# A change to a kernel

A Trainium2 kernel in raw Bass. Each change is traced through the code before it is run; then its result is given, and at the end why.

## The inputs

From the reference program:

~~~python
kernel_name = 'mk_cond_resid_d4_seqx_r4_0da226'
~~~

The reference program's inputs, by name, type and shape:

~~~text
x: float32 [2, 1024, 256]
cond_64: float32 [2, 64]
fside_16xSxS_0: float32 [16, 1024, 1024]
mask_BxS_bf1: bool [2, 1024]
mask_BxS_bk0: bool [2, 1024]
L0_cond_g_norm: float32 [256]
L0_cond_Wq: float32 [256, 1024]
L0_cond_Wkv: float32 [256, 128]
L0_cond_q_scale: float32 [64]
L0_cond_k_scale: float32 [64]
L0_cond_null_attn_bias: float32 [16]
L0_cond_w0: float32 [1, 256]
L0_cond_b0: float32 [256]
L0_cond_g0: float32 [256]
L0_cond_w1: float32 [256, 256]
L0_cond_b1: float32 [256]
L0_cond_g1: float32 [256]
L0_cond_w2: float32 [256, 16]
L0_cond_b2: float32 [16]
L0_cond_Wout: float32 [1024, 256]
L0_cond_g_out: float32 [256]
L1_cond_g_in: float32 [256]
L1_cond_null_attn_bias: float32 [16]
L1_cond_Wq: float32 [256, 1024]
L1_cond_Wkv: float32 [256, 128]
L1_cond_Wo: float32 [1024, 256]
L1_cond_g_out: float32 [256]
L2_cond_wt: float32 [8, 256]
L2_cond_wg: float32 [8, 64]
L2_cond_w_gate: float32 [8, 256, 128]
L2_cond_w_up: float32 [8, 256, 128]
L2_cond_w_down: float32 [8, 128, 256]
L2_cond_sw_gate: float32 [256, 256]
L2_cond_sw_up: float32 [256, 256]
L2_cond_sw_down: float32 [256, 256]
L3_cond_wt: float32 [8, 256]
L3_cond_wg: float32 [8, 64]
L3_cond_w_gate: float32 [8, 256, 128]
L3_cond_w_up: float32 [8, 256, 128]
L3_cond_w_down: float32 [8, 128, 256]
L3_cond_sw_gate: float32 [256, 256]
L3_cond_sw_up: float32 [256, 256]
L3_cond_sw_down: float32 [256, 256]
~~~

## The kernel

This version passes the check below. Parts that the changes do not touch are left out, as marked.

~~~python
import concourse.bass as bass
from concourse import mybir
from contextlib import ExitStack
F32 = mybir.dt.float32
F16 = mybir.dt.float16
I32 = mybir.dt.int32
U8 = mybir.dt.uint8
ALU = mybir.AluOpType
ACT = mybir.ActivationFunctionType
AX = mybir.AxisListType.X
P = 128
B, S, D = 2, 1024, 256
H, DH = 16, 64
INNER = H * DH
TILES = S // P
KC = D // P
HU = 4
HG = H // HU
UNITS = HG * B
STEPS = 2 * TILES
UW = HU * DH
E, M = 8, 128
SM = 256
G = 64
CHUNK = 4
CHUNKS = B * TILES // CHUNK
EB = E + SM // M
WS = 256.0
BIG = 60000.0
NEG = -1.0e30
EPS = 1e-5
TAB = S + P
class Plan:
    def __init__(self):
        self.steps = STEPS * UNITS * HU
        self.groups = []
        self.first_group = []
        for n in range(self.steps):
            self.first_group.append(len(self.groups))
            nk = self.tile(n) + 1
            for j in range(0, nk, 4):
                self.groups.append((n, j, min(4, nk - j)))
        self.first_group.append(len(self.groups))
    def tile(self, n):
        return (n // (UNITS * HU)) % TILES
    def layer(self, n):
        return n // (UNITS * HU * TILES)
    def unit(self, n):
        return n // HU
    def of(self, n):
        return range(self.first_group[n], self.first_group[n + 1])
    def at(self, n):
        return list(self.of(n)) if 0 <= n < self.steps else []
    def groups_done(self, n):
        return self.first_group[n + 1]
def model(nc, a, out):
    plan = Plan()
    N = plan.steps
    ctx = ExitStack()
    with ctx:
        def sb(name, shape, dt=F32):
            return ctx.enter_context(nc.sbuf_tensor(name, shape, dt))
        def pb(name, shape):
            return ctx.enter_context(nc.psum_tensor(name, shape, F32))
        def sem(name):
            return ctx.enter_context(nc.semaphore(name))
        table = nc.dram_tensor("rel_table", (H, P, TAB + P), F32).ap()
# ... lines 68 to 106 left out
        ot_hi = sb("ot_hi", [P, UW], F16)
        ot_lo = sb("ot_lo", [P, UW], F16)
# ... lines 109 to 163 left out
        def moe_view(layer, hl, off, n):
            base = 2 * off_base[off]
            size = off_size[off]
            return moe_h[layer][:, base + hl * size: base + hl * size + n]
        sizes = {"gate": 2048, "up": 2048, "down": 2048, "sgate": 512, "sup": 512, "sdown": 512}
        off_base, off_size, at = {}, {}, 0
        for name, size in sizes.items():
            off_base[name], off_size[name] = at, size
            at += size
        sc = [pb(f"sc{i}", [P, S]) for i in range(2)]
        tp = [pb(f"tp{i}", [P, 512]) for i in range(2)]
        op = pb("op", [P, 512])
        aux = pb("aux", [P, 512])
        def free_banks(n):
            return 0 <= n < N - 4 and all(plan.tile(i) < TILES // 2 for i in range(n + 1, n + 4))
        def banks(n):
            if free_banks(n):
                return aux, sc[n // 2 % 2][:, 512:1024]
            return aux, aux
        def sems(part, names):
            return {name: sem(part + "_" + name) for name in names.split()}
        setup = sems("setup", """mhalf ident rel kn0 place ones penalty big pad nss nrinv nkd nt nka nkb
                    mt mtd cb lg lgh stats rstd z tanh h pt t mm tab""")
        s = sems("attn", """scores bias biased probs
                    pt p_hi p_lo pv
                    q_proj q_ss q_r q_nd q_na q_t q_hi q_lo q_dup q_null null
                    x_st x_rs xn xt xt_hi xt_lo kv kv_act kv_r kv_d kv_v k_dup kt k_hi k_lo
                    d_null p_null denom r_den o_null o_raw o_n ot ot_hi ot_lo y y_s y_acc
                    y_st y_rs y_n x_new""")
        f = sems("moe", """xt xt_hi xt_lo logit shifted exp comb gu tenth leaky h h_hi h_lo down y out""")
        job_done = sem("job_done")
# ... lines 195 to 200 left out
        def bcast(ap, n):
            return bass.AP(ap.tensor, ap.offset, [[0, P], [1, n]])
        def flat(t):
            names_ = {3: "p a b -> p (a b)", 4: "p a b c -> p (a b c)"}
            return t.rearrange(names_[len(t.shape)]) if len(t.shape) > 2 else t
        jobs = []
        for i, pre in ((0, "L0_cond_"), (1, "L1_cond_")):
# ... lines 208 to 215 left out
            def ends(name):
                return moe_view(i, 0, name, sizes[name]), moe_view(i, 1, name, sizes[name])
# ... lines 218 to 228 left out
        PIECE = 256
        pieces = []
        job_end = []
# ... lines 232 to 244 left out
        def kv_acts(T):
            return 5 * min(T + 1, TILES) + 3 * max(0, T + 1 - TILES)
        def load_at(jn):
            return 4 * (jn - 3) + 1 + (TILES * HG // 2 if jn >= 6 else 0)
        def y_adds(u):
            T, at_ = divmod(u, UNITS)
            return T * (UNITS - B) + max(0, at_ - B + 1)
        def load_job(eng, jn):
            if jn >= 2:
                eng.wait_ge(job_done, job_end[jn - 2])
            for src, at_, (c, n_) in jobs[jn][0]:
                eng.dma_start(stage[:, jn % 2, at_:at_ + c * n_].rearrange("p (c n) -> p c n", c=c),
                              src).then_inc(s_stage[jn % 2], 16)
# ... lines 258 to 272 left out
        HEAD_LOADS = 13
        NU = N // HU
        U0 = NU // 2
        STEP_N = UNITS * HU
        FIRST, LAST = -20, N + 8
        TABLE_AT = {-20: 3, -18: 4, -16: 5, -14: 6, -12: 7, -8: 8}
# ... lines 279 to 308 left out
        def _(pool):
            gp = nc.gpsimd
            chain = [0]
            def link(ins):
                chain[0] += 1
                ins.then_inc(pool_chain, 1)
                pool.wait_ge(pool_chain, chain[0])
# ... lines 316 to 326 left out
            def rel_rstd(r):
                pool.wait_ge(setup["stats"], r + 1)
                link(gp.tensor_scalar(r_rs[:, :], r_mv[:, :, 1], EPS, 0.0, ALU.add, ALU.add))
                gp.tensor_tensor(r_rs[:, :], r_rs[:, :], mhalf[:, 0:TILES], ALU.pow).then_inc(setup["rstd"], 1)
# ... lines 331 to 340 left out
            def piece(n):
                jn, hi, lo, at_, w, gain, gc = pieces[n]
                pool.wait_ge(s_stage[jn % 2], stage_value[jn])
                src = stage[:, jn % 2, at_:at_ + w]
                if gain is None:
                    link(gp.tensor_scalar(src, src, WS, 1.0, ALU.mult, ALU.mult))
                else:
                    link(gp.tensor_scalar(src, src, g_in[gain][:, gc:gc + 1], WS, ALU.mult, ALU.mult))
                link(gp.tensor_copy(hi, src))
                gp.tensor_tensor(lo, src, hi, ALU.subtract).then_inc(job_done, 1)
            split = [0]
            def split_to(n):
                while split[0] < n:
                    piece(split[0])
                    split[0] += 1
            pool.wait_ge(s_in["head"], 16 * HEAD_LOADS)
            pool.wait_ge(setup["nss"], 1)
            link(gp.tensor_tensor(null_r[:, :], null_r[:, :], mhalf[:, 0:1], ALU.pow))
            gp.tensor_scalar(null_r[:, :], null_r[:, :], 1e12, 1.0, ALU.min, ALU.mult).then_inc(setup["nrinv"], 1)
            split_to(job_end[0])
            for n in range(FIRST, LAST):
                m, k = divmod(n, HU)
                if TABLE_AT.get(n) == 4:
                    rel_rstd(1)
                if k == 1 and 1 <= m <= NU:
                    u = m - 1
                    pool.wait_ge(s["o_raw"], u + 1)
                    pool.wait_ge(s["r_den"], u + 1)
                    if u >= 1:
                        pool.wait_ge(s["ot"], u)
                    gp.tensor_tensor(o_n[:, :, :], o_raw[:, :, :],
                                     r_den[:, :].unsqueeze(2).to_broadcast([P, HU, DH]), ALU.mult)\
                        .then_inc(s["o_n"], 1)
                if k == 1 and 0 <= m + 3 < U0:
                    u = m + 3
                    pool.wait_ge(s["q_ss"], HU * (u + 1))
                    if u >= 1:
                        pool.wait_ge(s["q_nd"], u)
                    link(gp.tensor_tensor(q_r[:, :], q_ss[:, :], mhalf[:, 0:HU], ALU.pow))
                    link(gp.tensor_scalar(q_r[:, :], q_r[:, :], 1e12 / WS, 1.0, ALU.min, ALU.mult))
# ... lines 381 to 385 left out
                if at_g == 0 and TILES * HG <= g < STEPS * HG:
# ... lines 387 to 389 left out
                    gp.affine_select(out=blk, in_=blk, compare_op=ALU.is_ge, fill=NEG, base=0,
                                     pattern=[[0, HU], [-1, P]], channel_multiplier=1).then_inc(s["bias"], 1)
                if k == 3 and 0 <= m < NU:
                    u = m
                    pool.wait_ge(s["probs"], HU * (u + 1))
                    gp.tensor_tensor(d_null[:, :], neg_max[:, u % 2, :], neg_null[:, u % 2, :], ALU.subtract)\
                        .then_inc(s["d_null"], 1)
                if k == 0 and 2 <= m <= NU + 1 and (m - 2) % UNITS >= B:
                    u = m - 2
                    pool.wait_ge(s["y_s"], u + 1)
# ... lines 400 to 402 left out
                    gp.tensor_tensor(y_t, y_t, y_s[:, :], ALU.add).then_inc(s["y_acc"], 1)
                if k == 0 and 1 <= m <= NU:
                    u = m - 1
                    pool.wait_ge(s["p_null"], u + 1)
# ... lines 407 to 410 left out
                        pool.wait_ge(s["o_raw"], u)
                    gp.tensor_tensor(o_null[:, :, :], null_v[:, :].unsqueeze(1).to_broadcast([P, HU, DH]),
                                     p_null[:, :].unsqueeze(2).to_broadcast([P, HU, DH]), ALU.mult)\
                        .then_inc(s["o_null"], 1)
                for T in range(STEPS):
                    n0 = T * STEP_N
                    if n == n0 - 18:
                        pool.wait_ge(s["x_st"], T + 1)
                        link(gp.tensor_scalar(rstd[:, :], mv[:, :, 1], EPS, 0.0, ALU.add, ALU.add))
                        gp.tensor_tensor(rstd[:, :], rstd[:, :], mhalf[:, 0:B], ALU.pow).then_inc(s["x_rs"], 1)
                    if n == n0 - 12 and T < TILES:
                        pool.wait_ge(s["kv_act"], kv_acts(T))
                        link(gp.tensor_tensor(k_r[:, :], k_ss[:, :], mhalf[:, 0:B], ALU.pow))
                        gp.tensor_scalar(k_r[:, :], k_r[:, :], 1e12 / WS, 1.0, ALU.min, ALU.mult)\
                            .then_inc(s["kv_r"], 1)
                    if n == n0 - 10 and T < TILES:
                        pool.wait_ge(s["kv_d"], T + 1)
                        gp.tensor_copy(k_d[:, :, DH:2 * DH], k_d[:, :, 0:DH]).then_inc(s["k_dup"], 1)
                for p_ in range(STEPS * B):
                    T, bt = divmod(p_, B)
                    mu = T * UNITS + (HG - 1) * B + bt
                    if n == HU * (mu + 2) + 1:
# ... lines 433 to 435 left out
                    if n == HU * (mu + 2) + 3:
                        pool.wait_ge(s["y_n"], p_ + 1)
                        y_t = y_acc[:, bt, :]
                        link(gp.tensor_tensor(y_t, y_t, g_out[T // TILES][:, :], ALU.mult))
                        x_t = x[:, bt * TILES + T % TILES, :]
                        gp.tensor_tensor(x_t, x_t, y_t, ALU.add).then_inc(s["x_new"], 1)
                if n < 0 and split[0] < job_end[2]:
                    split_to(split[0] + 1)
                if k == 2 and job_end[2] <= split[0] < job_end[9] and n >= 2 * HU * load_at(pieces[split[0]][0]):
                    split_to(split[0] + 1)
            split_to(job_end[9])
            pool.wait_ge(s["biased"], N)
            for en in range(2 * CHUNKS * EB):
                if split[0] < len(pieces):
                    split_to(split[0] + 1)
                pool.wait_ge(f["h_hi"], en + 1)
                gp.tensor_tensor(h_lo[:, en % 4, :], h_f[:, en % 2, :], h_hi[:, en % 4, :], ALU.subtract)\
                    .then_inc(f["h_lo"], 1)
        @block.scalar
        def _(act):
# ... lines 456 to 460 left out
            for i, pre in ((0, "L0_cond_"), (1, "L1_cond_")):
                act.dma_start(g_in[i][:, :], a[pre + ("g_norm" if i == 0 else "g_in")].rearrange("(k p) -> p k", p=P),
                              allow_slow_non_contiguous=True).then_inc(s_in["head"], 16)
                act.dma_start(g_out[i][:, :], bcast(a[pre + "g_out"], D)).then_inc(s_in["head"], 16)
# ... lines 465 to 476 left out
            def table_stage(p_):
                r, part = divmod(p_, 4)
                if part == 2:
                    act.wait_ge(setup["z"], r + 1)
                    ac.activation(re, rh, ACT.Tanh, scale=0.5).then_inc(setup["tanh"], 1)
                elif part == 3:
                    for kc in range(KC):
                        act.wait_ge(setup["pt"], KC * r + kc + 1)
                        ac.activation(rht[:, kc, :, :].rearrange("p k n -> p (k n)"), sc[kc][:, :], ACT.Copy)\
                            .then_inc(setup["t"], 1)
            table_stage(2)
            act.wait_ge(setup["nt"], 1)
            ac.activation(kn_a[:, :], aux[:, 0:2 * P].rearrange("p (l n) -> p l n", l=2)[:, :, 0], ACT.Copy)\
                .then_inc(setup["nka"], 1)
            for n in range(FIRST, LAST):
# ... lines 492 to 496 left out
                if 0 <= i < N:
                    w = P * (plan.tile(i) + 1)
# ... lines 499 to 501 left out
                        act.wait_ge(s["pt"], plan.groups_done(i - 2))
                    if i % HU == 0 and u >= 2:
                        act.wait_ge(s["denom"], u - 1)
                    ac.activation(probs[:, i % 2, 0:w], biased[:, i % 2, 0:w], ACT.Exp,
                                  bias=neg_max[:, u % 2, i % HU:i % HU + 1], scale=-1.0,
                                  accum_out=rows[:, u % 2, i % HU:i % HU + 1]).then_inc(s["probs"], 1)
                if k == 3 and 0 <= m + 2 < NU:
                    u = m + 2
                    act.wait_ge(s["q_t"], u + 1)
                    if u >= 2:
                        act.wait_ge(s["scores"], HU * (u - 1))
                    ac.activation(q_b[0:DH, u % 2, :], first[0:DH, :], ACT.Copy).then_inc(s["q_hi"], 1)
                    act.wait_ge(s["q_hi"], u + 1)
                    ac.activation(q_a[0:DH, u % 2, :], q_b[0:DH, u % 2, :], ACT.Copy).then_inc(s["q_dup"], 1)
                if k == 0 and 1 <= m <= NU:
                    u = m - 1
                    act.wait_ge(s["d_null"], u + 1)
                    if u >= 1:
                        act.wait_ge(s["o_null"], u)
                    ac.activation(p_null[:, :], d_null[:, :], ACT.Exp).then_inc(s["p_null"], 1)
                if k == 1 and 0 <= m + 3 < NU:
                    u = m + 3
                    act.wait_ge(s["q_proj"], u + 1)
                    if u < U0:
                        if u >= 1:
                            act.wait_ge(s["q_nd"], u)
                        for h in range(HU):
                            ac.activation(q_sq[:, h, :], first[:, h * DH:(h + 1) * DH], ACT.Square,
                                          accum_out=q_ss[:, h:h + 1]).then_inc(s["q_ss"], 1)
                    ac.activation(q_n[:, u % 2, :], first[:, 0:UW], ACT.Copy, scale=1.0 if u < U0 else DH ** -0.5 / WS)\
                        .then_inc(s["q_na"], 1)
                def small():
                    for T in range(STEPS):
                        n0 = T * STEP_N
                        layer, t = divmod(T, TILES)
                        if n == n0 - 16:
                            act.wait_ge(s["xt"], T + 1)
                            if T >= 2:
                                act.wait_ge(s["q_proj"], UNITS * (T - 1))
                            ac.activation(xt[:, T % 2, 0, :, :, :].rearrange("p b c n -> p (b c n)"), second[:, :], ACT.Copy)\
                                .then_inc(s["xt_hi"], 1)
                        if n == n0 - 12:
                            act.wait_ge(s["kv"], T + 1)
                            if T >= 1:
                                act.wait_ge(s["kt"], T)
                            kv_ps = second[:, 0:B * 2 * DH].rearrange("p (b n) -> p b n", b=B)
                            if layer == 0:
                                for bt in range(B):
                                    ac.activation(k_sq[:, bt, :], kv_ps[:, bt, 0:DH], ACT.Square,
                                                  accum_out=k_ss[:, bt:bt + 1]).then_inc(s["kv_act"], 1)
                                    ac.activation(k_d[:, bt, 0:DH], kv_ps[:, bt, 0:DH], ACT.Copy).then_inc(s["kv_act"], 1)
                            else:
                                for i_ in range(2):
                                    ac.activation(k_d[:, :, i_ * DH:(i_ + 1) * DH], kv_ps[:, :, 0:DH], ACT.Copy,
                                                  scale=1.0 / WS).then_inc(s["kv_act"], 1)
                            ac.activation(v_s[layer][:, t::TILES, 0, :], kv_ps[:, :, DH:2 * DH], ACT.Copy, scale=1.0 / WS)\
                                .then_inc(s["kv_act"], 1)
                        if n == n0 - 8:
                            act.wait_ge(s["kt"], T + 1)
                            ac.activation(k_a[layer][:, :, t * P:(t + 1) * P],
                                          second[:, 0:B * P].rearrange("p (b n) -> p b n", b=B), ACT.Copy)\
                                .then_inc(s["k_hi"], 1)
                    if k == 2 and 0 <= m - 1 < NU:
                        u = m - 1
                        act.wait_ge(s["ot"], u + 1)
                        ac.activation(ot_hi[:, :], second[:, 0:UW], ACT.Copy).then_inc(s["ot_hi"], 1)
                    if k == 3 and 0 <= m - 1 < NU:
                        u = m - 1
                        act.wait_ge(s["y"], u + 1)
                        if u % UNITS < B:
                            if u >= UNITS:
                                act.wait_ge(s["x_new"], (u // UNITS - 1) * B + u % B + 1)
                            dst = y_acc[:, u % B, :]
                        else:
                            if y_adds(u) >= 2:
                                act.wait_ge(s["y_acc"], y_adds(u) - 1)
                            dst = y_s[:, :]
                        ac.activation(dst, second[:, 0:D], ACT.Copy, scale=1.0 / WS).then_inc(s["y_s"], 1)
# ... lines 580 to 591 left out
            def x_hi(cn):
                for kc, bank in enumerate((op, aux)):
                    act.wait_ge(f["xt"], KC * cn + kc + 1)
                    if cn >= 2 and kc == 0:
                        act.wait_ge(f["gu"], EB * (cn - 1))
                    ac.activation(mx_hi[:, cn % 2, kc, :], bank[:, :], ACT.Copy).then_inc(f["xt_hi"], 1)
            def gate_exp(cn):
                act.wait_ge(f["shifted"], cn + 1)
                ac.activation(gl[1][:, :, :], gl[0][:, :, :], ACT.Exp).then_inc(f["exp"], 1)
            x_hi(0)
            gate_exp(0)
            for en in range(2 * CHUNKS * EB):
                cn, e = divmod(en, EB)
                act.wait_ge(f["gu"], en + 1)
                if en >= 1:
                    act.wait_ge(f["leaky"], en)
                ac.activation(g_t, sc[en % 2][:, 0:512], ACT.Copy, scale=0.01 / WS).then_inc(f["tenth"], 1)
                act.wait_ge(f["h"], en + 1)
                if en >= 4:
# ... lines 611 to 617 left out
        def _(dve):
            ve = nc.vector
            chain = [0]
            def link(ins):
                chain[0] += 1
                ins.then_inc(dve_chain, 1)
                dve.wait_ge(dve_chain, chain[0])
# ... lines 625 to 695 left out
            for n in range(FIRST, LAST):
# ... lines 697 to 709 left out
                if 0 <= i < N:
                    w = P * (plan.tile(i) + 1)
# ... lines 712 to 720 left out
                    if g < TILES * HG:
                        dve.wait_ge(s_bias[g % 2], 16 * (g // 2 + 1))
                    else:
                        dve.wait_ge(s["bias"], g - TILES * HG + 1)
                    ve.tensor_tensor_reduce(out=biased[:, i % 2, 0:w], in0=sc[i % 2][:, 0:w],
                                            in1=bias[:, g % 2, i % HU, 0:w], scale=-1.0,
                                            scalar=neg_null[:, u % 2, i % HU:i % HU + 1],
                                            op0=ALU.add, op1=ALU.min,
                                            accum_out=neg_max[:, u % 2, i % HU:i % HU + 1]).then_inc(s["biased"], 1)
                for T in range(STEPS):
                    n0 = T * STEP_N
                    layer, t = divmod(T, TILES)
                    tiles = [bt * TILES + t for bt in range(B)]
                    if n == n0 - 18:
                        if layer == 1:
                            dve.wait_ge(s["x_new"], B * (T - TILES + 1))
                        for bt in range(B):
                            last = ve.bn_stats(st6[:, bt, :], x[:, tiles[bt], :])
                        link(last)
                        for bt in range(B):
                            last = ve.bn_aggr(mv[:, bt, :], st6[:, bt, :])
                        last.then_inc(s["x_st"], 1)
                    if n == n0 - 17:
                        dve.wait_ge(s["x_rs"], T + 1)
                        for bt in range(B):
                            last = ve.tensor_scalar(xn[:, bt, :], x[:, tiles[bt], :], mv[:, bt, 0:1],
                                                    rstd[:, bt:bt + 1], ALU.subtract, ALU.mult)
                        last.then_inc(s["xn"], 1)
                if k == 3 and 0 <= m + 2 < NU:
                    u = m + 2
                    dve.wait_ge(s["q_hi"], u + 1)
                    ve.tensor_tensor(q_a[DH:P, u % 2, :], first[0:DH, :], q_b[0:DH, u % 2, :], ALU.subtract)\
                        .then_inc(s["q_lo"], 1)
                if k == 0 and 0 <= m + 1 < NU:
                    u = m + 1
                    hg = (u % UNITS) // B
                    dve.wait_ge(s["q_null"], u + 1)
                    if u >= 2:
                        dve.wait_ge(s["d_null"], u - 1)
                    ve.scalar_tensor_tensor(neg_null[:, u % 2, :], first[:, 0:HU], -1.0,
                                            null_b[u // U0][:, hg * HU:(hg + 1) * HU], ALU.mult, ALU.subtract)\
                        .then_inc(s["null"], 1)
                def small():
                    for T in range(STEPS):
                        n0 = T * STEP_N
                        layer, t = divmod(T, TILES)
                        if n == n0 - 16:
                            dve.wait_ge(s["xt_hi"], T + 1)
                            ve.tensor_tensor(xt[:, T % 2, 1, :, :, :].rearrange("p b c n -> p (b c n)"), second[:, :],
                                             xt[:, T % 2, 0, :, :, :].rearrange("p b c n -> p (b c n)"), ALU.subtract)\
                                .then_inc(s["xt_lo"], 1)
                        if n == n0 - 12:
                            dve.wait_ge(s["kv_act"], kv_acts(T))
                            kv_ps = second[:, 0:B * 2 * DH].rearrange("p (b n) -> p b n", b=B)
                            ve.scalar_tensor_tensor(v_s[layer][:, t::TILES, 1, :], kv_ps[:, :, DH:2 * DH], 1.0 / WS,
                                                    v_s[layer][:, t::TILES, 0, :], ALU.mult, ALU.subtract)\
                                .then_inc(s["kv_v"], 1)
                        if n == n0 - 8:
                            dve.wait_ge(s["k_hi"], T + 1)
                            cols = slice(t * P, (t + 1) * P)
                            ve.tensor_tensor(k_b[layer][0:DH, :, cols],
                                             second[0:DH, 0:B * P].rearrange("p (b n) -> p b n", b=B),
                                             k_a[layer][0:DH, :, cols], ALU.subtract).then_inc(s["k_lo"], 1)
                    if k == 2 and 0 <= m - 1 < NU:
                        u = m - 1
                        dve.wait_ge(s["ot_hi"], u + 1)
                        ve.tensor_tensor(ot_lo[:, :], second[:, 0:UW], ot_hi[:, :], ALU.subtract).then_inc(s["ot_lo"], 1)
                now = plan.at(n)
                for j in range(max(1, len(now))):
# ... lines 790 to 792 left out
                        dve.wait_ge(s["p_hi"], gi + 1)
                        ve.tensor_tensor(p_lo[:, gi % 4, 0:nb * P], tp[gi % 2][:, 0:nb * P],
                                         p_hi[:, gi % 4, 0:nb * P], ALU.subtract).then_inc(s["p_lo"], 1)
                    if j == 0:
                        small()
                for T in range(TILES):
                    if n == T * STEP_N - 11:
                        dve.wait_ge(s["kv_r"], T + 1)
                        for bt in range(B):
                            last = ve.scalar_tensor_tensor(k_d[:, bt, 0:DH], k_d[:, bt, 0:DH],
                                                           k_r[:, bt:bt + 1], k_scale[:, :], ALU.mult, ALU.mult)
                        last.then_inc(s["kv_d"], 1)
                for p_ in range(STEPS * B):
# ... lines 806 to 815 left out
            def x_lo(cn):
                for kc, bank in enumerate((op, aux)):
                    dve.wait_ge(f["xt_hi"], KC * cn + kc + 1)
                    ve.tensor_tensor(mx_lo[:, cn % 2, kc, :], bank[:, :], mx_hi[:, cn % 2, kc, :], ALU.subtract)\
                        .then_inc(f["xt_lo"], 1)
            def over_e(t_):
                return t_[:, :].unsqueeze(2).to_broadcast([P, CHUNK, E])
            def gate_shift(cn):
                layer, ch = divmod(cn, CHUNKS)
                bt = ch * CHUNK // TILES
                dve.wait_ge(f["logit"], cn + 1)
                link(ve.scalar_tensor_tensor(gl[2][:, :, :], aux[:, 0:CHUNK * E].rearrange("p (t e) -> p t e", t=CHUNK),
                                             0.5 / WS, lg_half[:, layer, bt, :].unsqueeze(1).to_broadcast([P, CHUNK, E]),
                                             ALU.mult, ALU.add))
                link(ve.reduce_max(gm[0][:, :], gl[2][:, :, :], AX))
                ve.tensor_tensor(gl[0][:, :, :], gl[2][:, :, :], over_e(gm[0]), ALU.subtract).then_inc(f["shifted"], 1)
# ... lines 832 to 892 left out
        def _(pe):
            te = nc.tensor
            def three(out_, l_hi, l_lo, r_hi, r_lo, first, last):
                te.matmul(out_, l_hi, r_hi, start=first, stop=False)
                te.matmul(out_, l_hi, r_lo, start=False, stop=False)
                return te.matmul(out_, l_lo, r_hi, start=False, stop=last)
# ... lines 899 to 917 left out
            def table_stage(p_):
# ... lines 919 to 922 left out
                for kc in range(KC):
                    for k in range(TILES):
                        last = te.transpose(sc[kc][:, k * P:(k + 1) * P], rh[:, k, kc * P:(kc + 1) * P], ident[:, :])
                    last.then_inc(setup["pt"], 1)
                pe.wait_ge(setup["t"], KC * (r + 1))
                if r == 0:
                    pe.wait_ge(s_in["w1"], 16)
                    for k in range(TILES):
                        for kc in range(KC):
                            last = te.matmul(sc[k // 4][:, (k % 4) * D:(k % 4 + 1) * D], rht[:, kc, k, :],
                                             w1_sb[:, kc, :], start=(kc == 0), stop=(kc == KC - 1))
                    last.then_inc(setup["mm"], 1)
                else:
                    pe.wait_ge(s_in["w2"], 2 * 16)
                    for i in range(2):
# ... lines 938 to 941 left out
                        last.then_inc(setup["mm"], 1)
            free = {0: [], 1: [], 2: [(setup["nkb"], 1)]}
            def release(b_):
                for sem_, value in free[b_]:
                    pe.wait_ge(sem_, value)
            def take(second_, *after):
                b_ = slot_n // 2 % 2 if second_ and free_banks(slot_n) else 2
                release(b_)
                free[b_] = after
            def pv(gi):
                n, j0, nb = plan.groups[gi]
                layer, h = plan.layer(n), n % HU
                bt = plan.unit(n) % B
                nk = plan.tile(n) + 1
                u = plan.unit(n)
                if gi == plan.first_group[n] and h == 0 and u >= 1:
                    pe.wait_ge(s["o_raw"], u)
                if gi == plan.first_group[n] and plan.unit(n) % UNITS == 0 and h == 0:
                    pe.wait_ge(s["kv_v"], plan.unit(n) // UNITS + 1)
                pe.wait_ge(s["p_lo"], gi + 1)
                o_h = op[:, h * DH:(h + 1) * DH]
                for jj in range(nb):
                    j = j0 + jj
                    v_hi = v_s[layer][:, bt * TILES + j, 0, :]
                    v_lo = v_s[layer][:, bt * TILES + j, 1, :]
                    cols = slice(jj * P, (jj + 1) * P)
                    last = three(o_h, p_hi[:, gi % 4, cols], p_lo[:, gi % 4, cols], v_hi, v_lo,
                                 j == 0, j == nk - 1)
                last.then_inc(s["pv"], 1)
            for n in range(FIRST, LAST):
# ... lines 972 to 977 left out
                if 0 <= i < N:
                    layer, t, u = plan.layer(i), plan.tile(i), plan.unit(i)
# ... lines 980 to 983 left out
                    if h == 0:
                        pe.wait_ge(s["q_dup"], u + 1)
                        pe.wait_ge(s["q_lo"], u + 1)
                        if u % UNITS == 0:
                            pe.wait_ge(s["k_lo"], u // UNITS + 1)
# ... lines 989 to 995 left out
                    for c0 in range(0, w, 512):
                        cw = min(512, w - c0)
                        o_ = sc[i % 2][:, c0:c0 + cw]
                        te.matmul(o_, q_a[:, u % 2, cols], k_a[layer][:, bt, c0:c0 + cw], start=True, stop=False)
                        last = te.matmul(o_, q_b[:, u % 2, cols], k_b[layer][:, bt, c0:c0 + cw],
                                         start=False, stop=True)
                    last.then_inc(s["scores"], 1)
                if k == 3 and 0 <= m + 2 < NU:
                    u = m + 2
                    take(False, (s["q_lo"], u + 1))
                    pe.wait_ge(s["q_na"], u + 1)
                    if u < U0:
                        pe.wait_ge(s["q_nd"], u + 1)
                    for h in range(HU):
                        last = te.transpose(first[0:DH, h * P:(h + 1) * P], q_n[:, u % 2, h * DH:(h + 1) * DH], ident[:, :])
                    last.then_inc(s["q_t"], 1)
                if k == 0 and 0 <= m + 1 < NU:
                    u = m + 1
                    layer = u // U0
                    take(False, (s["null"], u + 1))
                    pe.wait_ge(s["q_dup"], u + 1)
                    if u == 0:
                        pe.wait_ge(setup["big"], 1)
                    for h in range(HU):
                        cols = slice(h * P, (h + 1) * P)
                        te.matmul(first[:, h:h + 1], q_a[:, u % 2, cols], kn_a[:, layer:layer + 1], start=True, stop=False)
                        last = te.matmul(first[:, h:h + 1], q_b[:, u % 2, cols], kn_b[:, layer:layer + 1],
                                         start=False, stop=True)
                    last.then_inc(s["q_null"], 1)
                if k == 1 and 0 <= m + 3 < NU:
                    u = m + 3
                    layer = u // U0
                    T, hg, bt = u // UNITS, (u % UNITS) // B, u % B
                    take(False, (s["q_na"], u + 1), (s["q_ss"], HU * min(u + 1, U0)))
                    if hg == 0:
                        pe.wait_ge(s["xt_lo"], T + 1)
                        if T % TILES == 0:
                            pe.wait_ge(job_done, job_end[3 * layer + 1])
                    for kc in range(KC):
                        cols = slice(hg * UW, (hg + 1) * UW)
                        last = three(first[:, 0:UW], xt[:, T % 2, 0, bt, kc, :], xt[:, T % 2, 1, bt, kc, :],
                                     wq[layer][:, 0, kc, cols], wq[layer][:, 1, kc, cols],
                                     kc == 0, kc == KC - 1)
                    last.then_inc(s["q_proj"], 1)
                def small():
                    for T in range(STEPS):
                        n0 = T * STEP_N
                        layer, t = divmod(T, TILES)
                        if n == n0 - 16:
                            take(True, (s["xt_lo"], T + 1))
                            pe.wait_ge(s["xn"], T + 1)
                            for bt in range(B):
                                for kc in range(KC):
                                    at_ = (bt * KC + kc) * P
                                    last = te.transpose(second[:, at_:at_ + P], xn[:, bt, kc * P:(kc + 1) * P], ident[:, :])
                            last.then_inc(s["xt"], 1)
                        if n == n0 - 12:
                            take(True, (s["kv_v"], T + 1))
                            pe.wait_ge(s["xt_lo"], T + 1)
                            if t == 0:
                                pe.wait_ge(job_done, job_end[3 * layer])
                            for bt in range(B):
                                for kc in range(KC):
                                    last = three(second[:, bt * 2 * DH:(bt + 1) * 2 * DH],
                                                 xt[:, T % 2, 0, bt, kc, :], xt[:, T % 2, 1, bt, kc, :],
                                                 wkv[layer][:, 0, kc, :], wkv[layer][:, 1, kc, :],
                                                 kc == 0, kc == KC - 1)
                            last.then_inc(s["kv"], 1)
                        if n == n0 - 8:
                            take(True, (s["k_lo"], T + 1))
                            if layer == 0:
                                pe.wait_ge(s["k_dup"], T + 1)
                            for bt in range(B):
                                last = te.transpose(second[:, bt * P:(bt + 1) * P], k_d[:, bt, :], ident[:, :])
                            last.then_inc(s["kt"], 1)
                    if k == 2 and 0 <= m - 1 < NU:
                        u = m - 1
                        take(True, (s["ot_lo"], u + 1))
                        pe.wait_ge(s["o_n"], u + 1)
                        o_f = o_n[:, :, :].rearrange("p h d -> p (h d)")
                        for cc in range(UW // P):
                            last = te.transpose(second[:, cc * P:(cc + 1) * P], o_f[:, cc * P:(cc + 1) * P], ident[:, :])
                        last.then_inc(s["ot"], 1)
                    if k == 3 and 0 <= m - 1 < NU:
                        u = m - 1
                        layer, hg = u // U0, (u % UNITS) // B
                        take(True, (s["y_s"], u + 1))
                        if u % U0 == 0:
                            pe.wait_ge(job_done, job_end[3 * layer + 2])
                        for cc in range(UW // P):
                            rows_ = hg * (UW // P) + cc
                            last = three(second[:, 0:D], ot_hi[:, cc * P:(cc + 1) * P], ot_lo[:, cc * P:(cc + 1) * P],
                                         wo[layer][:, 0, rows_, :], wo[layer][:, 1, rows_, :],
                                         cc == 0, cc == UW // P - 1)
                        last.then_inc(s["y"], 1)
# ... lines 1091 to 1122 left out
            def logits(cn):
                layer = cn // CHUNKS
                pe.wait_ge(f["xt_lo"], KC * (cn + 1))
                for i_ in range(CHUNK):
                    cols = slice(i_ * P, (i_ + 1) * P)
                    for kc in range(KC):
                        last = three(aux[:, i_ * E:(i_ + 1) * E], mx_hi[:, cn % 2, kc, cols], mx_lo[:, cn % 2, kc, cols],
                                     wt_s[:, layer, 0, kc, :], wt_s[:, layer, 1, kc, :], kc == 0, kc == KC - 1)
                last.then_inc(f["logit"], 1)
            def gate_up(en):
# ... lines 1133 to 1136 left out
                if cn % CHUNKS == 0:
                    pe.wait_ge(job_done, job_end[9 + 4 * layer] if e >= E else job_end[7 + 4 * layer])
                for name, at_ in (("gate", 0), ("up", 512)):
                    for kc in range(KC):
# ... lines 1141 to 1149 left out
            def down(en):
# ... lines 1151 to 1153 left out
                if cn % CHUNKS == 0:
                    pe.wait_ge(job_done, job_end[9 + 4 * layer] if e >= E else job_end[8 + 4 * layer])
                name, c0 = ("down", e * D) if e < E else ("sdown", (e - E) * D)
                size = 2048 if e < E else 512
# ... lines 1158 to 1179 left out
def kernel(**inputs):
# ... lines 1181 to 1185 left out
    for name, value in inputs.items():
# ... lines 1187 to 1190 left out
        aps[name] = nc.dram_tensor("in_" + name, v.shape, mybir.dt.from_np(v.dtype), kind="ExternalInput").ap()
    out = nc.dram_tensor("out", (B, S, D), F32, kind="ExternalOutput").ap()
# ... lines 1193 to 1195 left out
~~~

## The check

Each version is built for the chip and then run in the instruction-level simulator with its race detector on. The run must end, and the outputs must be finite and agree with the reference within bounds. A version can fail by a data race, a semaphore race, a deadlock, NaN or inf, wrong values, a read of memory that it has not written, or a refusal by the build. The simulator fills memory that was never written with NaN and refuses most reads of bytes that still belong to an earlier tile.

## Change 1, to the kernel above

~~~diff
--- before.py
+++ after.py
@@ -178,7 +178,7 @@
             return 0 <= n < N - 4 and all(plan.tile(i) < TILES // 2 for i in range(n + 1, n + 4))
         def banks(n):
             if free_banks(n):
-                return aux, sc[n // 2 % 2][:, 512:1024]
+                return aux, sc[n % 2][:, 512:1024]
             return aux, aux
         def sems(part, names):
             return {name: sem(part + "_" + name) for name in names.split()}
@@ -371,7 +371,7 @@
                     gp.tensor_tensor(o_n[:, :, :], o_raw[:, :, :],
                                      r_den[:, :].unsqueeze(2).to_broadcast([P, HU, DH]), ALU.mult)\
                         .then_inc(s["o_n"], 1)
-                if k == 1 and 0 <= m + 3 < U0:
+                if k == 2 and 0 <= m + 3 < U0:
                     u = m + 3
                     pool.wait_ge(s["q_ss"], HU * (u + 1))
                     if u >= 1:
@@ -414,16 +414,16 @@
                         .then_inc(s["o_null"], 1)
                 for T in range(STEPS):
                     n0 = T * STEP_N
-                    if n == n0 - 18:
+                    if n == n0 - 17:
                         pool.wait_ge(s["x_st"], T + 1)
                         link(gp.tensor_scalar(rstd[:, :], mv[:, :, 1], EPS, 0.0, ALU.add, ALU.add))
                         gp.tensor_tensor(rstd[:, :], rstd[:, :], mhalf[:, 0:B], ALU.pow).then_inc(s["x_rs"], 1)
-                    if n == n0 - 12 and T < TILES:
+                    if n == n0 - 11 and T < TILES:
                         pool.wait_ge(s["kv_act"], kv_acts(T))
                         link(gp.tensor_tensor(k_r[:, :], k_ss[:, :], mhalf[:, 0:B], ALU.pow))
                         gp.tensor_scalar(k_r[:, :], k_r[:, :], 1e12 / WS, 1.0, ALU.min, ALU.mult)\
                             .then_inc(s["kv_r"], 1)
-                    if n == n0 - 10 and T < TILES:
+                    if n == n0 - 9 and T < TILES:
                         pool.wait_ge(s["kv_d"], T + 1)
                         gp.tensor_copy(k_d[:, :, DH:2 * DH], k_d[:, :, 0:DH]).then_inc(s["k_dup"], 1)
                 for p_ in range(STEPS * B):
@@ -441,7 +441,7 @@
                         gp.tensor_tensor(x_t, x_t, y_t, ALU.add).then_inc(s["x_new"], 1)
                 if n < 0 and split[0] < job_end[2]:
                     split_to(split[0] + 1)
-                if k == 2 and job_end[2] <= split[0] < job_end[9] and n >= 2 * HU * load_at(pieces[split[0]][0]):
+                if k == 3 and job_end[2] <= split[0] < job_end[9] and n >= 2 * HU * load_at(pieces[split[0]][0]):
                     split_to(split[0] + 1)
             split_to(job_end[9])
             pool.wait_ge(s["biased"], N)
@@ -505,8 +505,8 @@
                     ac.activation(probs[:, i % 2, 0:w], biased[:, i % 2, 0:w], ACT.Exp,
                                   bias=neg_max[:, u % 2, i % HU:i % HU + 1], scale=-1.0,
                                   accum_out=rows[:, u % 2, i % HU:i % HU + 1]).then_inc(s["probs"], 1)
-                if k == 3 and 0 <= m + 2 < NU:
-                    u = m + 2
+                if k == 0 and 0 <= m + 1 < NU:
+                    u = m + 1
                     act.wait_ge(s["q_t"], u + 1)
                     if u >= 2:
                         act.wait_ge(s["scores"], HU * (u - 1))
@@ -519,7 +519,7 @@
                     if u >= 1:
                         act.wait_ge(s["o_null"], u)
                     ac.activation(p_null[:, :], d_null[:, :], ACT.Exp).then_inc(s["p_null"], 1)
-                if k == 1 and 0 <= m + 3 < NU:
+                if k == 2 and 0 <= m + 3 < NU:
                     u = m + 3
                     act.wait_ge(s["q_proj"], u + 1)
                     if u < U0:
@@ -534,13 +534,13 @@
                     for T in range(STEPS):
                         n0 = T * STEP_N
                         layer, t = divmod(T, TILES)
-                        if n == n0 - 16:
+                        if n == n0 - 15:
                             act.wait_ge(s["xt"], T + 1)
                             if T >= 2:
                                 act.wait_ge(s["q_proj"], UNITS * (T - 1))
                             ac.activation(xt[:, T % 2, 0, :, :, :].rearrange("p b c n -> p (b c n)"), second[:, :], ACT.Copy)\
                                 .then_inc(s["xt_hi"], 1)
-                        if n == n0 - 12:
+                        if n == n0 - 11:
                             act.wait_ge(s["kv"], T + 1)
                             if T >= 1:
                                 act.wait_ge(s["kt"], T)
@@ -556,7 +556,7 @@
                                                   scale=1.0 / WS).then_inc(s["kv_act"], 1)
                             ac.activation(v_s[layer][:, t::TILES, 0, :], kv_ps[:, :, DH:2 * DH], ACT.Copy, scale=1.0 / WS)\
                                 .then_inc(s["kv_act"], 1)
-                        if n == n0 - 8:
+                        if n == n0 - 7:
                             act.wait_ge(s["kt"], T + 1)
                             ac.activation(k_a[layer][:, :, t * P:(t + 1) * P],
                                           second[:, 0:B * P].rearrange("p (b n) -> p b n", b=B), ACT.Copy)\
@@ -731,7 +731,7 @@
                     n0 = T * STEP_N
                     layer, t = divmod(T, TILES)
                     tiles = [bt * TILES + t for bt in range(B)]
-                    if n == n0 - 18:
+                    if n == n0 - 17:
                         if layer == 1:
                             dve.wait_ge(s["x_new"], B * (T - TILES + 1))
                         for bt in range(B):
@@ -740,18 +740,18 @@
                         for bt in range(B):
                             last = ve.bn_aggr(mv[:, bt, :], st6[:, bt, :])
                         last.then_inc(s["x_st"], 1)
-                    if n == n0 - 17:
+                    if n == n0 - 16:
                         dve.wait_ge(s["x_rs"], T + 1)
                         for bt in range(B):
                             last = ve.tensor_scalar(xn[:, bt, :], x[:, tiles[bt], :], mv[:, bt, 0:1],
                                                     rstd[:, bt:bt + 1], ALU.subtract, ALU.mult)
                         last.then_inc(s["xn"], 1)
-                if k == 3 and 0 <= m + 2 < NU:
-                    u = m + 2
+                if k == 0 and 0 <= m + 1 < NU:
+                    u = m + 1
                     dve.wait_ge(s["q_hi"], u + 1)
                     ve.tensor_tensor(q_a[DH:P, u % 2, :], first[0:DH, :], q_b[0:DH, u % 2, :], ALU.subtract)\
                         .then_inc(s["q_lo"], 1)
-                if k == 0 and 0 <= m + 1 < NU:
+                if k == 1 and 0 <= m + 1 < NU:
                     u = m + 1
                     hg = (u % UNITS) // B
                     dve.wait_ge(s["q_null"], u + 1)
@@ -764,18 +764,18 @@
                     for T in range(STEPS):
                         n0 = T * STEP_N
                         layer, t = divmod(T, TILES)
-                        if n == n0 - 16:
+                        if n == n0 - 15:
                             dve.wait_ge(s["xt_hi"], T + 1)
                             ve.tensor_tensor(xt[:, T % 2, 1, :, :, :].rearrange("p b c n -> p (b c n)"), second[:, :],
                                              xt[:, T % 2, 0, :, :, :].rearrange("p b c n -> p (b c n)"), ALU.subtract)\
                                 .then_inc(s["xt_lo"], 1)
-                        if n == n0 - 12:
+                        if n == n0 - 11:
                             dve.wait_ge(s["kv_act"], kv_acts(T))
                             kv_ps = second[:, 0:B * 2 * DH].rearrange("p (b n) -> p b n", b=B)
                             ve.scalar_tensor_tensor(v_s[layer][:, t::TILES, 1, :], kv_ps[:, :, DH:2 * DH], 1.0 / WS,
                                                     v_s[layer][:, t::TILES, 0, :], ALU.mult, ALU.subtract)\
                                 .then_inc(s["kv_v"], 1)
-                        if n == n0 - 8:
+                        if n == n0 - 7:
                             dve.wait_ge(s["k_hi"], T + 1)
                             cols = slice(t * P, (t + 1) * P)
                             ve.tensor_tensor(k_b[layer][0:DH, :, cols],
@@ -796,7 +796,7 @@
                     if j == 0:
                         small()
                 for T in range(TILES):
-                    if n == T * STEP_N - 11:
+                    if n == T * STEP_N - 10:
                         dve.wait_ge(s["kv_r"], T + 1)
                         for bt in range(B):
                             last = ve.scalar_tensor_tensor(k_d[:, bt, 0:DH], k_d[:, bt, 0:DH],
@@ -945,7 +945,7 @@
                 for sem_, value in free[b_]:
                     pe.wait_ge(sem_, value)
             def take(second_, *after):
-                b_ = slot_n // 2 % 2 if second_ and free_banks(slot_n) else 2
+                b_ = slot_n % 2 if second_ and free_banks(slot_n) else 2
                 release(b_)
                 free[b_] = after
             def pv(gi):
@@ -1000,8 +1000,8 @@
                         last = te.matmul(o_, q_b[:, u % 2, cols], k_b[layer][:, bt, c0:c0 + cw],
                                          start=False, stop=True)
                     last.then_inc(s["scores"], 1)
-                if k == 3 and 0 <= m + 2 < NU:
-                    u = m + 2
+                if k == 0 and 0 <= m + 1 < NU:
+                    u = m + 1
                     take(False, (s["q_lo"], u + 1))
                     pe.wait_ge(s["q_na"], u + 1)
                     if u < U0:
@@ -1009,7 +1009,7 @@
                     for h in range(HU):
                         last = te.transpose(first[0:DH, h * P:(h + 1) * P], q_n[:, u % 2, h * DH:(h + 1) * DH], ident[:, :])
                     last.then_inc(s["q_t"], 1)
-                if k == 0 and 0 <= m + 1 < NU:
+                if k == 1 and 0 <= m + 1 < NU:
                     u = m + 1
                     layer = u // U0
                     take(False, (s["null"], u + 1))
@@ -1022,7 +1022,7 @@
                         last = te.matmul(first[:, h:h + 1], q_b[:, u % 2, cols], kn_b[:, layer:layer + 1],
                                          start=False, stop=True)
                     last.then_inc(s["q_null"], 1)
-                if k == 1 and 0 <= m + 3 < NU:
+                if k == 2 and 0 <= m + 3 < NU:
                     u = m + 3
                     layer = u // U0
                     T, hg, bt = u // UNITS, (u % UNITS) // B, u % B
@@ -1041,7 +1041,7 @@
                     for T in range(STEPS):
                         n0 = T * STEP_N
                         layer, t = divmod(T, TILES)
-                        if n == n0 - 16:
+                        if n == n0 - 15:
                             take(True, (s["xt_lo"], T + 1))
                             pe.wait_ge(s["xn"], T + 1)
                             for bt in range(B):
@@ -1049,7 +1049,7 @@
                                     at_ = (bt * KC + kc) * P
                                     last = te.transpose(second[:, at_:at_ + P], xn[:, bt, kc * P:(kc + 1) * P], ident[:, :])
                             last.then_inc(s["xt"], 1)
-                        if n == n0 - 12:
+                        if n == n0 - 11:
                             take(True, (s["kv_v"], T + 1))
                             pe.wait_ge(s["xt_lo"], T + 1)
                             if t == 0:
@@ -1061,7 +1061,7 @@
                                                  wkv[layer][:, 0, kc, :], wkv[layer][:, 1, kc, :],
                                                  kc == 0, kc == KC - 1)
                             last.then_inc(s["kv"], 1)
-                        if n == n0 - 8:
+                        if n == n0 - 7:
                             take(True, (s["k_lo"], T + 1))
                             if layer == 0:
                                 pe.wait_ge(s["k_dup"], T + 1)
~~~

### Trace

1. The diff, in order.
   - `banks`: the second bank becomes `sc[n % 2][:, 512:1024]`, was `n // 2 % 2`.
   - Pool: `q_r` moves k 1→2; `x_rs` n0-18→-17; `kv_r` -12→-11; `k_dup` -10→-9; later pieces k 2→3.
   - ACT: `q_hi`/`q_dup` from (k=3, m+2) to (k=0, m+1); `q_na`/`q_ss` k 1→2; `xt_hi` to -15; the kv copies to -11; `k_hi` to -7.
   - DVE: `x_st` to -17, `xn` to -16; `q_lo` to (k=0, m+1); `null` k 0→1; `xt_lo` to -15; `kv_v` to -11; `k_lo` to -7; `kv_d` to -10.
   - PE: `take` uses `slot_n % 2`; `q_t`, `q_null`, `q_proj`, `xt`, `kv`, `kt` each move one slot later.

2. Constants: UNITS=8, STEP_N=32, N=512, NU=128, U0=64. For unit u: `q_proj` 4u-11→4u-10, `q_t` 4u-5→4u-4, `q_null` 4u-4→4u-3. For u=0: -10, -4, -3. For u=127 they are 498, 504, 505. All lie inside range(-20, 520), so no event is lost. x for T=0 starts at -17, also inside.

3. Do writer and readers agree on the bank? ACT and DVE name it through `banks`, PE guards it through `take`. Both now use parity. At n=6 `ot` is in sc[0] and `free[0]` guards it; at n=7 `y` is in sc[1]. At n=17 (T=1) `xt` is in sc[1]. `release(b_)` waits for the old consumer before every new use. Where `slot_n` is assigned is left out; nothing in the diff changes it.

4. Can the second bank meet the scores? One sc tensor is [128, 1024] fp32, 4 KiB, two banks. Narrow scores (tile < 4, w ≤ 512) use the lower bank only. The Trainium skill's PSUM page puts collisions at bank × quadrant, so DVE reading the lower bank beside PE writing the upper is clean.
   - Exit: score 128 is the first wide one. `free_banks(124)` is true, `free_banks(125)` false. Last second uses: `ot` at 122 in sc[0], `y` at 123 in sc[1]. A release before wide scores would stand in the omitted lines 989-995; the `free` entries it can use are keyed by the same parity as the banks.
   - Re-entry: at 255, tile 7 is followed by tile 0, so 255 is free. `y` takes sc[1]; the old formula gave 127 % 2 = 1, the same bank. At 258 `ot` takes sc[0], whose last wide score was 254, and score 256 has already reused sc[0].

5. Does the table work still hold sc[0] upper when `ot` arrives at 6, where the old formula gave sc[1]? `ot` depends on `o_n`, which depends on probabilities made from `biased` on DVE; the table slots end at -8, before any of them. The score path passes through sc[0] and sc[1] after the table. Table lines are partly omitted, but this chain covers both tensors.

6. Is aux guarded in the new order? Per unit: k=0 `q_t`; k=1 `q_null`, then small T; k=2 `q_proj`, then `ot` (new pairing); k=3 `y`.
   - At k=2 in a wide tile, `take(True, ot_lo)` releases `q_na` and `q_ss`. ACT issues `q_n` before `small()`, so both arrive.
   - At k=1, `take(False, null)` releases `q_lo`. `q_null` waits explicitly only for `q_dup`, but reads DVE's half of `q_a`. With `free[2]` = (`q_lo`, u+1) set one slot before and no other aux user between, that release closes it.
   - `q_proj` at k=2 releases `null`, or the small T consumer.

7. Does ACT now deadlock at k=0? It waits `q_t` before issuing `p_null`. PE reaches `q_t` after its scores and needs `q_na` and `q_nd` of u, from `q_proj` six slots earlier, plus the release of aux, at most `y_s` from k=3 of the previous unit. ACT issued that `y_s` earlier. Nothing printed in the `q_t` path waits on the `p_null` of this slot. `d_null` for it comes from Pool at the previous k=3. No cycle appears.

8. `q_r` and `q_nd`. Pool waits `q_ss` at 4u-10, which ACT makes in the same slot after PE's `q_proj`. The line that increments `q_nd` is omitted. It must fall before `q_t`. If it is in slot 4u-10 or later, PE, ACT and Pool can reach their parts as long as their leading waits need only work done in earlier slots. An earlier slot would be trouble, and this cannot be read off.

9. Are q and null in time? Score 4u needs `q_dup` and `q_lo` of u, made at 4u-4, and stands first in its slot. A lead of three slots (4u-3) is satisfied; a lead of four would be a cycle. `free_banks` looks at n+1 to n+3, which fits a lead of three. `biased(4u)` needs `null` from 4u-3, later in the DVE body than `biased`. A lead of two (4u-2) is satisfied; a lead of three would be a cycle or race. The assignments of i are omitted. Double-buffered sc and `biased` fit leads 3, 2, 1 for scores, biased, probs, under which each stage waits only on an earlier slot. The slack is exactly used.

10. The x and kv chain: `x_st` and `x_rs` at -17 (DVE then Pool), `xn` -16, `xt`, `xt_hi`, `xt_lo` -15, `kv` and `kv_r` -11, `kv_d` -10, `k_dup` -9, `kt` and `k_lo` -7. Each consumer follows its producer. `q_proj` of 8T at 32T-10 follows `xt_lo`; score 32T follows `k_lo`. T=8 waits `x_new` ≥ 2 at slot 239, produced near slot 39. For T=15 the value 16 is produced at 263, before slot 463.

11. Weight pieces: by slot -10 Pool has split ten pieces after job 0, where old slot -11 had nine; wq needs 2048/256 = 8. Job 2 is ready before slot 7. Later pieces move one slot within the same group of four, and layer 1 first needs them at 245. No starvation.

12. Weighing: no printed line yields a race or a cycle. The riskiest access is `q_null` reading DVE's half of `q_a`, closed by the `q_lo` release in `take(False, ...)`. The remaining doubt is a hang from the unseen leads of scores and biased, or from the `q_nd` slot. The uniform shift fits the likely leads, so a pass is forecast, with a deadlock as the main alternative.

Verdict before the run: it passes the check (chance of passing: 73 in 100).

### Result

The version failed with a data race.

~~~text
RaceCondition: Single-core race (core 0)
READ(ot_hi) without proper synchronization with prior op WRITE(ot_hi) which is Activation instruction #85, but this READ is only synchronized with Activation instructions through #84.
Prior Instruction I-3847 : ACT Activation wait:S[attn_ot]>=1 out=[dt.float16@ot_hi_set:[[256, 128], [1, 256]]] in=[dt.float32@sc0_set+512:[[1024, 128], [1, 256]], 0, 1, 0] func=ActivationFunctionType.Copy  update:S[attn_ot_hi]++1
Current Instruction I-18441 :  PE Matmult wait:S[job_done]>=18 out=[dt.float32@sc1_set+512:[[1024, 128], [1, 256]]] in=[dt.float16@wo0_set:[[4096, 128], [1, 256]], dt.float16@ot_hi_set:[[256, 128], [1, 128]]] start_tensor_calc=True stop_tensor_calc=False tile_size=(128, 128) tile_position=(0, 0) 
~~~

## Trying a fix

The message says that the PE matmul reading `ot_hi` is ordered only after Activation #84, while #85, the `ot_hi` copy at slot 6, writes it. The PE `y` block at k=3 has no explicit wait for `ot_hi` or `ot_lo`. It relied on `take(True, (s["y_s"], u + 1))`. With `n // 2 % 2`, slots 4m+2 and 4m+3 shared a second bank, so that take released the entry (`ot_lo`, u+1) left by `ot`, and DVE makes `ot_lo` after waiting for `ot_hi`. With `slot_n % 2`, `ot` for u=0 is in sc[0] and `y` in sc[1]; the release reads another entry. Wide tiles still share aux. A repair has to order `y` after `ot_lo`; an explicit wait does so for every bank choice and keeps parity. Of the other consumers, `kv` waits for `xt_lo` itself, and layer 1's `kt` at -7 stays covered because `y` at -9 has the kv parity and releases `kv_v`, or aux does.

~~~diff
--- before.py
+++ after.py
@@ -1081,4 +1081,5 @@
                         layer, hg = u // U0, (u % UNITS) // B
                         take(True, (s["y_s"], u + 1))
+                        pe.wait_ge(s["ot_lo"], u + 1)
                         if u % U0 == 0:
                             pe.wait_ge(job_done, job_end[3 * layer + 2])
~~~

The added wait orders all `y` matmuls after the DVE subtraction into `ot_lo`, which itself waits for `ot_hi`, so both operands are covered. ACT and DVE issue those parts in the preceding slot after PE's `ot`, so no cycle with `y` is visible, and the counts are one per unit. The remaining risk is a second fault in left-out lines: the release before wide scores, or the place of `q_nd`. Neither contradicts the printed order, so a pass is likelier. Chance of passing: 85 in 100.

The patched version passed the check.

The pass confirms the missing `ot_lo` order and shows no deadlock from it; it was not run on a chip. The patch cures the fault and keeps the parity banks and shifted slots. In `aux` slots it repeats the release. Two sentences of the try, that slots 4m+2 and 4m+3 shared a second bank and that wide tiles still share `aux`, do not hold at m=63: `free_banks(254)` is false and `free_banks(255)` is true, so `ot` at 254 is in `aux` and `y` at 255 in `sc[1]`, before and after the change. There the `take(False, ...)` of `q_t` at k=3 used to release `ot_lo`; `q_t` has moved to k=0, no printed `take` of `aux` now stands between the two, and the explicit wait gives the order there too. Layer 1's `kt` has no wait of its own on `kv_v`.

## Why change 1 failed

The rule is in the code: PE must be ordered after ACT's write of `ot_hi` before a matmul reads it. Before the change, the bank pairing made `release` supply that order through `ot_lo`; at n=7 `free[1]` is empty, since the `take(True, ...)` calls at n<0 went to entry 2. A chip would be at risk too: the Trainium skill's overview calls unsynchronised concurrent access to the same memory a real hazard.

The trace in hindsight. Step 3 holds the facts and stops short: "`ot` is in sc[0] and `free[0]` guards it; at n=7 `y` is in sc[1]." It checked that each PSUM bank is free before reuse, and took that for all that `release` did. No step asked what orders the SBUF operands of `y`, whereas `q_null`, examined in step 6, got exactly that question and a correct answer.

Step 6 listed "k=3 `y`" for `aux` and skipped the narrow slots, where `ot` and `y` had just been separated. Step 12's "no printed line yields a race" is therefore false, and its riskiest access, `q_null` reading DVE's half of `q_a`, was one that really is closed: the patched version adds no wait there and passes. The deadlock kept as the main alternative did not appear in either run.

To carry over. When a change alters which bank or slot a release list is keyed by, list for each consumer the data waits it received through that release, and check that its input operands are still ordered as well as its output bank.
